# A change to a kernel

A Trainium2 kernel in raw Bass. Each change is traced through the code before it is run; then its result is given, and at the end why.

## The inputs

From the reference program:

~~~python
kernel_name = 'mk_gnn_preln_d4_gnn_r8_56a604'
~~~

The reference program's inputs, by name, type and shape:

~~~text
x: float32 [384, 512]
src: int32 [12672]
dst: int32 [12672]
edge_attr_128: float32 [12672, 128]
edge_type_2: int32 [12672]
L0_gnn_Wq: float32 [512, 512]
L0_gnn_Wk: float32 [512, 512]
L0_gnn_Wv: float32 [512, 512]
L0_gnn_bq: float32 [512]
L0_gnn_bk: float32 [512]
L0_gnn_bv: float32 [512]
L1_gnn_basis1: float32 [30, 512, 512]
L1_gnn_att1: float32 [2, 30]
L1_gnn_gate_w1: float32 [2, 512, 1]
L1_gnn_root1: float32 [512, 512]
L1_gnn_bias1: float32 [512]
L1_gnn_basis2: float32 [30, 512, 512]
L1_gnn_att2: float32 [2, 30]
L1_gnn_gate_w2: float32 [2, 512, 1]
L1_gnn_root2: float32 [512, 512]
L1_gnn_bias2: float32 [512]
L2_gnn_W1: float32 [512, 1024]
L2_gnn_att_src1: float32 [8, 128]
L2_gnn_att_dst1: float32 [8, 128]
L2_gnn_b1: float32 [1024]
L2_gnn_W2: float32 [1024, 512]
L2_gnn_att_src2: float32 [8, 64]
L2_gnn_att_dst2: float32 [8, 64]
L2_gnn_b2: float32 [512]
L3_gnn_W1: float32 [512, 640]
L3_gnn_b1: float32 [512]
L3_gnn_W2: float32 [512, 512]
L3_gnn_b2: float32 [512]
L3_gnn_W_ih: float32 [1536, 512]
L3_gnn_W_hh: float32 [1536, 512]
L3_gnn_b_ih: float32 [1536]
L3_gnn_b_hh: float32 [1536]
L3_gnn_gamma: float32 [512]
L3_gnn_beta: float32 [512]
L3_gnn_run_mean: float32 [512]
L3_gnn_run_var: float32 [512]
~~~

## The kernel

This version passes the check below. Parts that the changes do not touch are left out, as marked.

~~~python
from contextlib import ExitStack
import concourse.bass as bass
import concourse.mybir as mybir
from concourse.alu_op_type import AluOpType as ALU
ACT = mybir.ActivationFunctionType
AX_X = mybir.AxisListType.X
F32 = mybir.dt.float32
F32R = mybir.dt.float32r
BF16 = mybir.dt.bfloat16
F16 = mybir.dt.float16
I32 = mybir.dt.int32
P = 128
N = 384
NT = N // P
F = 512
FC = F // P
E = 12672
ET = E // P
ED = 128
HEADS = 8
D0 = F // HEADS
BASES = 30
REL = 2
LN_EPS = 1e-5
BN_EPS = 1e-5
SLOPE = 0.2
FAR = -1e30
C1, C2 = 128, 64
HALF = F // 2
SLOT = 2048
GR = 64
PJ = BASES // 2
PM = 3
TB = PJ // PM
PB = HALF // GR * TB
PS, DS = 4, 4
DB = BASES // 2
EB = 3
SR, VR = 6, 8
NB = 6
BW = N // NB
SLACK = 400
KEY = 1024
LB = 9
WIN = 128
LW = 27
STEP = 105
PAD = 12
LAG = 3
XR, AHEAD = 6, 3
LC = 3
LU = 6
def blocks_of(t):
    per = E // NB
    return [m for m in range(NB) if P * t - SLACK < per * (m + 1) and P * (t + 1) + SLACK > per * m]
VISITS = [(t, m) for t in range(ET) for m in blocks_of(t)]
FIRST = [min(v for v, (t, b) in enumerate(VISITS) if b == m) for m in range(NB)]
LAST = [max(v for v, (t, b) in enumerate(VISITS) if b == m) for m in range(NB)]
PLAIN = [sum(1 for u in range(v + 1) if u not in LAST) for v in range(len(VISITS))]
UPTO = [max(v for v, (u, b) in enumerate(VISITS) if u == t) + 1 for t in range(ET)]
def build(nc, a, out):
    with ExitStack() as ctx:
        def sb(name, shape, dt=F32):
            return ctx.enter_context(nc.sbuf_tensor(name, shape, dt))
        def sem(name):
            return ctx.enter_context(nc.semaphore(name))
        ps = ctx.enter_context(nc.psum_tensor("ps", [P, 8, 512], F32))
# ... lines 68 to 72 left out
        def w_rows(l, r, c):
            return w_mix[l][:, (r * FC + c) * F:(r * FC + c + 1) * F]
        with nc.sbuf_tensor("node_head", [P, 7168], F32), nc.sbuf_tensor("gxr", [P, 2, NT, F], F32R) as gxr:
# ... lines 76 to 93 left out
        iota32 = sb("iota32", [P, N])
# ... lines 95 to 98 left out
        dstw_f = sb("dstw_f", [P, ET])
        outside = sb("outside", [P, 1])
        outside_i = sb("outside_i", [P, 1], I32)
        zero = sb("zero", [P, 2], BF16)
        mixc = sb("mixc", [P, 2, BASES, REL])
# ... lines 104 to 126 left out
        C = [C1, C2]
# ... lines 128 to 156 left out
        agg = mixm[:, 0:1536].rearrange("p (t n) -> p t n", t=NT)
        aggT = mixm[:, 1536:3072].rearrange("p (c n) -> p c n", c=FC)
        ls_exp = mixm[:, 4096:5632].rearrange("p (t n) -> p t n", t=NT)
        mT = mixm[:, 4096:5632].rearrange("p (c n) -> p c n", c=FC)
        bn_rows = mixm[:, 5632:6656].rearrange("p (a n) -> p a n", a=2)
        gh = node[:, 0:4608].rearrange("p (t n) -> p t n", t=NT)
        got = node[:, 4608:9216].rearrange("p (q n) -> p q n", q=LB)
        ea = node[:, 9216:10368].rearrange("p (m n) -> p m n", m=LB // LC)
        tmp = node[:, 4608:9216].rearrange("p (q n) -> p q n", q=LB)
        idx = sb("idx", [P, LB // LC, LC], I32)
        bn = sb("bn", [P, 5, FC])
        bn_ve = sb("bn_ve", [P, FC])
        bn_y0 = sb("bn_y0", [P, FC])
        bn_y1 = sb("bn_y1", [P, FC])
        bn_s = sb("bn_s", [P, 2, FC])
        with nc.sbuf_tensor("early", [P, 1472], F32) as early:
            src_f, v_f, typ0, start_f, lo_f, hi_f = (early[:, ET * n:ET * (n + 1)] for n in range(6))
            edge_i = early[:, 6 * ET:9 * ET].bitcast(I32).rearrange("p (e n) -> p e n", e=3)
            keys = early[:, 9 * ET:9 * ET + N].bitcast(F16).rearrange("p (e n) -> p e n", e=2)
            v7 = early[:, 9 * ET + N:9 * ET + N + NT * D0].rearrange("p (t n) -> p t n", t=NT)
# ... lines 177 to 181 left out
        with nc.sbuf_tensor("mats", [P, 4, NT, N], F32) as mats:
            cnt, cntT = mats[:, 0], mats[:, 1]
        with nc.sbuf_tensor("mats_head", [P, 2, NT, N], F32), nc.sbuf_tensor("counts", [P, 2, NT, N], F32R) as counts:
# ... lines 185 to 191 left out
        zs = mixm[:, 3072:3584]
        sq = mixm[:, 6656:6656 + 2 * 3 * WIN].rearrange("p (k e n) -> p k e n", k=2, e=3)
        oh_w = oh_r[:].rearrange("p k (e n) -> p k e n", e=3)
        nodes_dram = nc.dram_tensor("nodes_scratch", (N, F), F32, kind="Internal").ap()
        ld_x, ld_edge, ld_l0, ld_mixc, ld_l1 = (sem(f"ld_{n}") for n in ("x", "edge", "l0", "mixc", "l1"))
        ld_wvm, ld_row0 = sem("ld_wvm"), sem("ld_row0")
        ld_sp = sem("ld_sp")
# ... lines 199 to 249 left out
        place_ok = sem("place_ok")
        x2_ok = sem("x2_ok")
        ld_ga = [sem("ld_ga0"), sem("ld_ga1")]
        ld_gaT = [sem("ld_gaT0"), sem("ld_gaT1")]
        ld_gaa = sem("ld_gaa")
        ld_gab = sem("ld_gab")
        ld_l3 = sem("ld_l3")
        ld_ih = sem("ld_ih")
        ld_b3 = sem("ld_b3")
        ld_ea = [sem(f"ld_ea{m}") for m in range(LB // LC)]
        ld_got = [sem(f"ld_got{q}") for q in range(LB)]
        set_ok = sem("set_ok")
        av_mm = sem("av_mm")
        av_ok = sem("av_ok")
        wa_mm = sem("wa_mm")
        wa_ok = sem("wa_ok")
        aT_mm = sem("aT_mm")
        aT_ok = sem("aT_ok")
        aT_lo_ok = sem("aT_lo_ok")
# ... lines 269 to 301 left out
        lo_ok = sem("lo_ok")
        sq_ok = sem("sq_ok")
        ow_ok = sem("ow_ok")
        z_ok = sem("z_ok")
        z_used = sem("z_used")
        scat = sem("scat")
        agg_v = sem("agg_v")
        aggT_mm = sem("aggT_mm")
# ... lines 310 to 322 left out
        def bank3(b, w):
            return bank[b][:, 0:NT * w].rearrange("p (t n) -> p t n", t=NT)
        def cols(t):
            return slice(t * P, (t + 1) * P)
        YB = [5, 0, 4, 5, 0, 4, 5, 0]
        OB = [1, 2, 3]
        HX = [(0, 0, 1), (1, 0, 2), (2, 0, 3), (0, 1, 2), (1, 1, 3), (2, 1, 2)]
        HX_AS = [[2, 1, 2, 1, 2, 1, 2, 1], [3] * HEADS]
        HX_PV = [[4, 4, 4], [4, 4]]
# ... lines 332 to 336 left out
        HB = [[0, 4, 5, 1] if s == 2 else [0, 1, 2, 3] for s in range(5)]
        GB = [1, 2, 3, 1, 2, 3, 1, 2, 3]
        HALVES = [slice(0, HALF), slice(HALF, F)]
        GK = [(2 + k) % 8 for k in range(12)]
        GI = {(t, e): 3 * t + e + 1 + (e == 2 and t == NT - 1) for t in range(NT) for e in range(3)}
        GP = [(t, c) for t in range(NT) for c in (HALVES if t == NT - 1 else [slice(0, F)])]
        block = ctx.enter_context(nc.Block())
        @block.sync
        def _(sp):
            sp.dma_start(edge_i[:], a["edge"]).then_inc(ld_edge, 16)
            sp.dma_start(x[:], a["x"]).then_inc(ld_x, 16)
            sp.dma_start(wqkv, a["wqkv"]).then_inc(ld_l0, 16)
            sp.dma_start(bqk[:], a["bqk"]).then_inc(ld_l0, 16)
            sp.dma_start(pairc[:], a["pairc"]).then_inc(ld_sp, 16)
            def load_p(b):
                if b >= PS:
                    sp.wait_ge(p_used, b - PS + 1)
                sp.dma_start(ring_p[:, b % PS, :], a["basis_p"][b]).then_inc(ld_p[b % PS], 16)
# ... lines 355 to 357 left out
                load_p(b)
            sp.dma_start(gw[:], a["gw"]).then_inc(ld_l1, 16)
            sp.dma_start(rows[:, 1:3], a["rows"][1:3].partition_broadcast(P)).then_inc(ld_l1, 16)
            for b in range(PS, 10):
                load_p(b)
            sp.dma_start(roots, a["roots"]).then_inc(ld_l1, 16)
            for b in range(10, 2 * PB):
                load_p(b)
            sp.wait_ge(rg_mm, NT)
            for g in range(2):
                sp.dma_start(ga_a[g][:, :, :], a["ga_a"][:, HEADS * g:HEADS * g + HEADS // (g + 1)]).then_inc(ld_gaa, 16)
            sp.dma_start(ga_wT[0], a["ga_w1T"]).then_inc(ld_gaT[0], 16)
            sp.dma_start(w1b[:], a["w1b"]).then_inc(ld_l3, 16)
            sp.dma_start(bn[:], a["bn"]).then_inc(ld_l3, 16)
            sp.wait_ge(p_used, 2 * PB)
            sp.dma_start(ga_w[0], a["ga_w1"]).then_inc(ld_ga[0], 16)
            sp.dma_start(ga_b, a["ga_b"].partition_broadcast(P)).then_inc(ld_gab, 16)
            sp.dma_start(b1, a["b1"].partition_broadcast(P)).then_inc(ld_l3, 16)
            sp.wait_ge(mix_done, 4 * BASES + 2 * LU)
# ... lines 377 to 385 left out
            sp.wait_ge(pv_used, 2 * HEADS)
            sp.dma_start(w_ih, a["w_ih"]).then_inc(ld_ih, 16)
            sp.dma_start(b_ih, a["b_ih"].partition_broadcast(P)).then_inc(ld_b3, 16)
            def edges(i, first):
                for m in range(LB // LC):
                    if not first:
                        sp.wait_ge(sum_ok, i * LB + (LC * m - LB + LC))
                    at = bass.ds(i * (LB // LC) + m, 1)
                    sp.dma_start(ea[:, m:m + 1, :], a["edge_attr"][:, at, :]).then_inc(ld_ea[m], 16)
                    sp.dma_start(idx[:, m:m + 1, :], a["src_idx"][:, at, :]).then_inc(ld_ea[m], 16)
            edges(0, True)
            sp.wait_ge(pn_ok, NT)
            sp.dma_start(nodes_dram.rearrange("(t p) n -> p t n", p=P), agg).then_inc(pn_st, 16)
            for i in range(1, ET // LB):
                edges(i, False)
            for n, (t, c) in enumerate(GP):
                sp.wait_ge(out_ok, n + 1)
                sp.dma_start(out[:, t, c], x[:, t, c]).then_inc(out_sem, 16)
            sp.wait_ge(out_sem, 16 * len(GP))
        @block.gpsimd
        def _(pool):
            nc.gpsimd.iota(iota32[:], [[1, N]], base=0, channel_multiplier=0,
                           allow_small_or_imprecise_dtypes=True)
            nc.gpsimd.iota(keys, [[KEY, 2], [1, N]], base=0, channel_multiplier=0,
                           allow_small_or_imprecise_dtypes=True)
            for f, end in ((lo_f, 0), (hi_f, 1)):
                t = 0
                while t < ET:
                    edge = min(blocks_of(t)) if end == 0 else max(blocks_of(t)) + 1
                    u = t
                    while u < ET and edge == (min(blocks_of(u)) if end == 0 else max(blocks_of(u)) + 1):
                        u += 1
                    nc.gpsimd.memset(f[:, t:u], float(BW * edge))
                    t = u
            for w in range(0, ET, LW):
# ... lines 421 to 423 left out
            def load_d(k):
                if k >= DS:
                    pool.wait_ge(mix_done, 4 * (k - DS) + 4)
                pool.dma_start(ring_d[:, k % DS, :], a["basis_d"][k]).then_inc(ld_d[k % DS], 16)
            pool.wait_ge(ld_x, 16)
            pool.dma_start(rows[:, 0], a["rows"][0].partition_broadcast(P)).then_inc(ld_row0, 16)
            pool.dma_start(mixc[:], a["mixc"].partition_broadcast(P)).then_inc(ld_mixc, 16)
            pool.wait_ge(ld_l0, 32)
            for k in range(DS):
                load_d(k)
            pool.wait_ge(ld_sp, 16)
            pool.wait_ge(place_ok, 1)
            for l in range(2):
                for j in range(PJ):
# ... lines 438 to 441 left out
            for k in range(DS, 2 * DB):
                load_d(k)
            for n in range(2 * HEADS):
                pool.wait_ge(exg_ok, n + 1)
                hd = n % HEADS
                nc.gpsimd.tensor_tensor(ex[hd % XR], ex[hd % XR], cnt, ALU.mult).then_inc(pg_ok, 1)
            pool.wait_ge(pn_st, 16)
            def gathers(i, first):
                for q in range(LB):
                    if q % LC == 0:
                        pool.wait_ge(ld_ea[q // LC], i * 32 + 32)
                    if not first:
                        pool.wait_ge(lo_ok, i * LB + (q - LB + 1))
                    nc.gpsimd.indirect_dma_start(
                        out=got[:, q, :], out_offset=None, in_=nodes_dram,
                        in_offset=bass.IndirectOffsetOnAxis(ap=idx[:, q // LC, q % LC:q % LC + 1], axis=0)
                    ).then_inc(ld_got[q], 16)
            gathers(0, True)
            for i in range(1, ET // LB):
                gathers(i, False)
        @block.scalar
        def _(act):
            def ln_act(s, before=None):
                act.wait_ge(ln_var, s + 1)
                nc.scalar.activation(lnv[:], ve[:], ACT.Ln).then_inc(s_step, 1)
                act.wait_ge(s_step, (s if before is None else before) + 1)
                nc.scalar.activation(y0[:], lnv[:], ACT.Exp, scale=-0.5).then_inc(ln_y, 1)
                act.wait_ge(ln_scale, s + 1)
                for t in (0, 2):
                    nc.scalar.activation(h[:, t, :], x[:, t, :], ACT.Relu, bias=nbias[:, t:t + 1],
                                         scale=rstd[:, t:t + 1]).then_inc(h_ok, 1)
            def hT_act(s):
                for c in (1, 3):
                    act.wait_ge(hT_mm, FC * s + c + 1)
                    nc.scalar.copy(hT[:, c, :], bank[HB[s][c]][:, 0:N]).then_inc(hT_s, 1)
            def rows_out(n):
                act.wait_ge(p_used, TB * (n + 1))
                l, q = divmod(n, HALF // 64)
                for r in range(REL):
                    to = w_rows(l, r, q // 2)[64 * (q % 2):64 * (q % 2) + 64, :]
                    nc.scalar.copy(to, bank[6 + n % 2][64 * r:64 * r + 64, :]).then_inc(w_cp, 1)
            def relational_act(l):
# ... lines 484 to 488 left out
                for r in range(REL):
                    for t in range(NT):
                        nc.scalar.activation(gx_hi[:, t, :], h[:, t, :], ACT.Identity,
                                             scale=gate[:, t, r:r + 1]).then_inc(gx_hi_ok, 1)
                    for g in range(r * FC, (r + 1) * FC):
                        act.wait_ge(yT_mm, REL * FC * l + g + 1)
# ... lines 495 to 500 left out
            for e, t_ in enumerate((qT, kT)):
                both = slice(D0 * e, D0 * (e + 1))
                nc.scalar.activation(t_, bank[0][both, 0:N], ACT.Identity, bias=bqk[both, :]).then_inc(qk_ok, 1)
            act.wait_ge(l0_mm, 3)
            nc.scalar.activation(mean, bank[3][:, 0:F - D0], ACT.Identity, scale=1.0 / N).then_inc(mean_ok, 1)
            def block_out(m):
                act.wait_ge(blk_mm, m + 1)
                half = slice(BW * (m % 2), BW * (m % 2) + BW)
                for e, cT in enumerate((c1T, c0T)):
                    nc.scalar.copy(cT[half, m // 2, :], bank[4 + m % 2][BW * e:BW * (e + 1), 0:N]).then_inc(blk_cp, 1)
# ... lines 511 to 521 left out
            for t in range(NT):
                act.wait_ge(sc_ok, t + 1)
                nc.scalar.activation(att[:, t, :], att[:, t, :], ACT.Exp, bias=smax[:, t:t + 1],
                                     scale=float(D0) ** -0.5, accum_out=ssum[:, t:t + 1]).then_inc(ex_ok, 1)
            act.wait_ge(deg_mm, 1)
            nc.scalar.copy(deg_row[:], bank[5][:, 0:N]).then_inc(deg_ok, 1)
# ... lines 528 to 538 left out
            def attention_act(g):
# ... lines 540 to 544 left out
                def hx_out(n):
                    t, part, b = HX[n]
                    act.wait_ge(hx_mm, 2 * NT * g + n + 1)
                    nc.scalar.copy(hx[g][:, t, part * heads:(part + 1) * heads, 0:nh],
                                   bank[b][:, 0:heads * nh].rearrange("p (h n) -> p h n", h=heads)).then_inc(hx_ok, 1)
# ... lines 550 to 554 left out
                def low(hd):
                    n = g * HEADS + hd
                    act.wait_ge(rb_mm, 2 * n + 2)
                    if g or hd >= XR:
                        act.wait_ge(pv_mm, g * HEADS + max(hd - XR + 1, 0))
                    for t in range(NT):
                        nc.scalar.activation(ex[hd % XR][:, t, :], bank[6 + hd % 2][:, 0:N], ACT.Identity,
                                             bias=as02[:, t, hd:hd + 1]).then_inc(low_ok, 1)
                low(0)
                low(1)
                for hd in range(HEADS):
                    act.wait_ge(lr_ok, g * HEADS + hd + 1)
                    nc.scalar.activation(ex[hd % XR], ex[hd % XR], ACT.Exp).then_inc(exg_ok, 1)
                    if g == 0 and hd < NT:
                        hx_out(NT + hd)
                    if g == 1 and hd in (0, 3):
                        hx_out(NT + 1 + hd // 3)
                    if hd + 2 < HEADS:
                        low(hd + 2)
            def staged(n, b):
                act.wait_ge(av_mm, n + 1)
                nc.scalar.copy((waT[0], waT[1][:, 0:F], waT[1][:, F:2 * F])[n], bank[b][0:40, :]).then_inc(av_ok, 1)
            def folded(g, b):
                act.wait_ge(wa_mm, g + 1)
                kc = FC * (g + 1)
                nc.scalar.copy(wa[g][:], bank[b][:, 0:kc * 40].rearrange("p (c n) -> p c n", c=kc)).then_inc(wa_ok, 1)
# ... lines 581 to 594 left out
            act.wait_ge(s_step, 5)
            nc.scalar.activation(bn_y0[:], bn_y0[:], ACT.Exp, scale=-0.5).then_inc(bn_y, 1)
            act.wait_ge(ls_max, 1)
            for t in range(NT):
                ins = nc.scalar.activation(ls_exp[:, t, :], o_ga[1][:, t, :], ACT.Exp, bias=lmax[:, t:t + 1],
                                           accum_out=lsum[:, t:t + 1])
            ins.then_inc(s_step, 1)
            act.wait_ge(s_step, 6)
            nc.scalar.activation(lsum[:], lsum[:], ACT.Ln).then_inc(ls_sum, 1)
            def window_out(w):
                act.wait_ge(scat, min((w + 1) * LW, ET))
                if w:
                    act.wait_ge(z_used, w)
                nc.scalar.copy(zs, bank[7][:, :]).then_inc(z_ok, 1)
            def squares(k):
                if k >= 2:
                    act.wait_ge(ow_ok, k - 1)
                for e in range(3):
                    ins = nc.scalar.activation(sq[:, k % 2, e, :], iota32[:, 0:WIN], ACT.Square,
                                               bias=dstw_f[:, 3 * k + e:3 * k + e + 1], scale=-1.0)
                ins.then_inc(sq_ok, 1)
            def marks(k):
                act.wait_ge(sq_ok, k + 1)
                if k >= 3:
                    act.wait_ge(scat, 3 * (k - 2))
                nc.scalar.activation(oh_w[:, k % 3], sq[:, k % 2], ACT.Relu, bias=ones[:, 0:1], scale=-1.0
                                     ).then_inc(ow_ok, 1)
            def upper(i, q, first):
                act.wait_ge(sum_ok, i * LB + (q + 1))
                if not (first and q < 3):
                    act.wait_ge(scat, i * LB + (q - 2))
                nc.scalar.activation(m_hi[:, q % 3, :], got[:, q, :], ACT.Relu).then_inc(hi_ok, 1)
            def upper_all():
                for q in range(LB):
                    upper(0, q, True)
                with act.Fori(1, ET // LB) as i:
                    for q in range(LB):
                        upper(i, q, False)
            def upper_windows():
                squares(0)
                squares(1)
                marks(0)
                marks(1)
                for t in range(ET):
                    if t > LW and t % LW == 2:
                        window_out(t // LW - 1)
                    upper(t // LB, t % LB, t < LB)
                    k = t // 3 + 1
                    if t % 3 == 0 and 2 <= k < ET // 3:
                        squares(k)
                    if t % 3 == 1 and 2 <= k < ET // 3:
                        marks(k)
                window_out((ET - 1) // LW)
            strays = act.value_load(outside_i[0:1, 0:1])
            with act.If(strays > 0):
                upper_all()
            with act.Else():
                upper_windows()
            act.wait_ge(sums_ok, 1)
            for c in (1, 3):
                nc.scalar.copy(aggT[:, c, :], bank[c][:, PAD:PAD + N]).then_inc(aggT_s, 1)
            nc.scalar.preload_act_table_set("sigmoid_and_others")
            def update_gate(t):
                act.wait_ge(gz_v, t + 1)
                nc.scalar.activation(gz[:, t % 2], gz[:, t % 2], ACT.Sigmoid).then_inc(gz_s, 1)
            def reset_gate(n):
                t, c = GP[n]
                act.wait_ge(gr_v, n + 1)
                nc.scalar.activation(gr[:, t % 2, c], gr[:, t % 2, c], ACT.Sigmoid).then_inc(gr_s, 1)
            def candidate(n):
                t, c = GP[n]
                act.wait_ge(gn_v, n + 1)
                nc.scalar.activation(gn[:, t % 2, c], gn[:, t % 2, c], ACT.Tanh).then_inc(gn_s, 1)
# ... lines 668 to 676 left out
        def _(dve):
            steps = [0]
            def link(ins):
                steps[0] += 1
                ins.then_inc(v_step, 1)
                dve.wait_ge(v_step, steps[0])
            def ln_vec(s, fill=(), ready=None):
                for t in range(NT):
                    if ready is not None:
                        ready(t)
                    ins = nc.vector.bn_stats(stats[:, t, :], x[:, t, :])
                link(ins)
                for t in range(NT):
                    ins = nc.vector.bn_aggr(mv[:, t, :], stats[:, t, :])
                ln_rest(s, ins, fill)
# ... lines 692 to 706 left out
            def hT_vec(s):
                for c in (0, 2):
                    dve.wait_ge(hT_mm, FC * s + c + 1)
                    nc.vector.tensor_copy(hT[:, c, :], bank[HB[s][c]][:, 0:N]).then_inc(hT_v, 1)
            flat = mixc[:].rearrange("p l b r -> p (l b) r")
            def mix(u):
# ... lines 713 to 716 left out
                for r in range(REL):
                    acc = w_mix[layer][:, (r * FC + 2) * F:(r * FC + 4) * F]
                    scale = flat[:, u:u + 1, r]
                    if b == 0:
                        nc.vector.tensor_scalar(acc, basis, scale, None, ALU.mult).then_inc(mix_done, 1)
                    else:
                        dve.wait_ge(mix_done, 2 * u + r - 1)
# ... lines 724 to 738 left out
            def gated(l, r):
                for t in range(NT):
                    dve.wait_ge(gx_hi_ok, NT * (REL * l + r) + t + 1)
                    nc.vector.scalar_tensor_tensor(out=gx_lo[:, t, :], in0=h[:, t, :], scalar=gate[:, t, r:r + 1],
                                                   in1=gx_hi[:, t, :].bitcast(F32), op0=ALU.mult,
                                                   op1=ALU.subtract).then_inc(gx_ok, 1)
# ... lines 745 to 783 left out
            nc.vector.reduce_sum(hsum[:], hT[:], AX_X).then_inc(hsum_ok, 1)
            def make_s(k, at):
                nc.vector.tensor_scalar(oh_s[:, k, :], keys[:, 0, :], src_f[:, at], None, ALU.is_equal)
            def make_d(k, m, at):
                nc.vector.tensor_scalar(oh_d[:, k], keys[:, :, BW * m:BW * (m + 1)], v_f[:, at], None,
                                        ALU.is_equal).then_inc(oh_ok, 1)
            def visited(v):
                if v in LAST:
                    dve.wait_ge(blk_mm, LAST.index(v) + 1)
                else:
                    dve.wait_ge(oh_used, PLAIN[v])
# ... lines 795 to 815 left out
            def both_types(k):
                dve.wait_ge(blk_cp, 4 * (k + 1))
                nc.vector.tensor_tensor(cntT[:, k, :], c0T[:, k, :].bitcast(F32),
                                        c1T[:, k, :].bitcast(F32), ALU.add).then_inc(cntT_ok, 1)
# ... lines 820 to 891 left out
            def add_second(t):
                dve.wait_ge(rg_mm, NT + t + 1)
                nc.vector.tensor_tensor(x[:, t, :], x[:, t, :], bank[OB[t]], ALU.add).then_inc(x2_ok, 1)
                dve.wait_ge(x2_ok, t + 1)
# ... lines 896 to 929 left out
                def leaky(hd):
                    n = done + hd
                    dve.wait_ge(rb_mm, 2 * n + 1)
                    for t in range(NT):
                        dve.wait_ge(low_ok, NT * n + t + 1)
                        ins = nc.vector.scalar_tensor_tensor(
                            out=ex[hd % XR][:, t, :], in0=bank[4 + hd % 2][:, 0:N], scalar=acols[:, t, hd:hd + 1],
                            in1=ex[hd % XR][:, t, :], op0=ALU.add, op1=ALU.max)
                    ins.then_inc(lr_ok, 1)
# ... lines 939 to 951 left out
                def residual(k):
                    at = slice(2 * C2 * k, 2 * C2 * (k + 1))
                    dve.wait_ge(pv_used, HEADS + 2 * k + 2)
                    link(nc.vector.tensor_tensor(x[:, :, at], x[:, :, at], o_ga[1][:, :, at], ALU.add))
                    for t in range(NT):
                        ins = nc.vector.bn_stats(part_stats[:, t, k, :], x[:, t, at])
                    return ins
# ... lines 959 to 998 left out
            def edge_sum(i, q):
                dve.wait_ge(ld_got[q], i * 16 + 16)
                dve.wait_ge(pre_mm, i * LB + (q + 1))
                nc.vector.tensor_tensor(got[:, q, :], got[:, q, :], bank[4 + q % 3], ALU.add).then_inc(sum_ok, 1)
# ... lines 1003 to 1031 left out
            def lower(i, q):
                dve.wait_ge(hi_ok, i * LB + (q + 1))
                nc.vector.scalar_tensor_tensor(out=m_lo[:, q % 3, :], in0=got[:, q % LB, :], scalar=0.0,
                                               in1=m_hi[:, q % 3, :].bitcast(F32), op0=ALU.max,
                                               op1=ALU.subtract).then_inc(lo_ok, 1)
            def messages(i, first, width):
                for q in range(LB):
                    if not (first and q < LAG):
                        edge_sum(i, q)
                    if not (first and q < 3):
                        dve.wait_ge(scat, i * LB + (q - 2))
                    if width == N:
                        nc.vector.tensor_scalar(oh_r[:, q % 3, :], iota32[:],
                                                dst_f[:, bass.ds(i * LB + q, 1)], None, ALU.is_equal)
                    if not (first and q < 1):
                        lower(i, q - 1)
            with dve.If(strays > 0):
                messages(0, True, N)
                with dve.Fori(1, ET // LB) as i:
                    messages(i, False, N)
            with dve.Else():
                for i in range(ET // LB):
                    messages(i, i == 0, WIN)
            lower(ET // LB - 1, LB - 1)
            dve.wait_ge(sums_ok, 1)
# ... lines 1057 to 1063 left out
            def update_sum(t):
                dve.wait_ge(gi_mm, GI[t, 0])
                nc.vector.tensor_tensor(gz[:, t % 2], bank[GK[GI[t, 0]]], gh[:, t, F:2 * F], ALU.add).then_inc(gz_v, 1)
            def reset_sum(n):
                t, c = GP[n]
                dve.wait_ge(gi_mm, GI[t, 1] + n - t)
                nc.vector.tensor_tensor(gr[:, t % 2, c], bank[GK[GI[t, 1] + n - t]][:, c], gh[:, t, c], ALU.add).then_inc(gr_v, 1)
            def update_used(t):
                dve.wait_ge(gz_s, t + 1)
                link(nc.vector.tensor_tensor(gd[:, t % 2], gz[:, t % 2], h[:, t, :], ALU.mult))
                nc.vector.tensor_tensor(x[:, t, :], x[:, t, :], gd[:, t % 2], ALU.add)
                return nc.vector.scalar_tensor_tensor(out=gz[:, t % 2], in0=gz[:, t % 2], scalar=1.0,
                                                      in1=bn_rows[:, 0, :], op0=ALU.subtract, op1=ALU.mult)
            def reset_used(n):
                t, c = GP[n]
                dve.wait_ge(gr_s, n + 1)
                link(nc.vector.tensor_tensor(gr[:, t % 2, c], gr[:, t % 2, c], gh[:, t, 2 * F:3 * F][:, c], ALU.mult))
                return nc.vector.tensor_tensor(gr[:, t % 2, c], gr[:, t % 2, c], b_ih[:, 2 * F:3 * F][:, c], ALU.add)
            def candidate_sum(n):
                t, c = GP[n]
                dve.wait_ge(gi_mm, GI[t, 2] + n - t)
                nc.vector.tensor_tensor(gn[:, t % 2, c], bank[GK[GI[t, 2] + n - t]][:, c], gr[:, t % 2, c], ALU.add
                                        ).then_inc(gn_v, 1)
            def blend(n):
                t, c = GP[n]
                dve.wait_ge(gn_s, n + 1)
                link(nc.vector.tensor_tensor(gn[:, t % 2, c], gn[:, t % 2, c], gz[:, t % 2, c], ALU.mult))
                nc.vector.tensor_tensor(x[:, t, c], x[:, t, c], gn[:, t % 2, c], ALU.subtract).then_inc(out_ok, 1)
# ... lines 1092 to 1109 left out
        def _(pe):
            def chain(o, pairs, first=True, last=True):
                for n, (l, r) in enumerate(pairs):
                    ins = nc.tensor.matmul(o, l, r, start=first and n == 0, stop=last and n == len(pairs) - 1)
                return ins
            def transpose_h(s, ready):
                for t in range(NT):
                    ready(t)
                    for c in range(FC):
                        ins = nc.tensor.transpose(bank[HB[s][c]][:, cols(t)], h[:, t, cols(c)], ident[:])
                        if t == NT - 1:
                            ins.then_inc(hT_mm, 1)
            def normalised(s):
                def ready(t):
                    if t == 1:
                        pe.wait_ge(h_v, s + 1)
                    else:
                        pe.wait_ge(h_ok, 2 * s + 1 + t // 2)
                return ready
            folds = [(0, 0, j, 4) for j in range(HEADS)] + [(1, half, j, 6 + half) for half in range(2) for j in range(FC)]
            def attention_vectors(count):
                for g, half, j, b in folds[:count]:
                    if j == 0:
                        pe.wait_ge(ld_gaT[g], 16)
                        pe.wait_ge(ld_gaa, 32)
                    ins = nc.tensor.matmul(bank[b][0:40, :], ga_a[g][:, j, :], ga_wT[g][:, j, half * F:(half + 1) * F],
                                           start=j == 0, stop=j == HEADS // (g + 1) - 1)
                    if j == HEADS // (g + 1) - 1:
                        ins.then_inc(av_mm, 1)
                del folds[:count]
            def fold(g, b):
                pe.wait_ge(av_ok, 2 * g + 1)
                for c in range(FC * (g + 1)):
                    ins = nc.tensor.transpose(bank[b][:, 40 * c:40 * (c + 1)], waT[g][:, cols(c)], ident[0:40, 0:40])
                ins.then_inc(wa_mm, 1)
            def mix_rows(b):
                n = b // TB
                if b % PB == 0:
                    pe.wait_ge(sp_ok, b // PB + 1)
                if b % TB == 0 and n >= 2:
                    pe.wait_ge(w_cp, REL * (n - 1))
                pe.wait_ge(ld_p[b % PS], 16 * (b // PS + 1))
                for m in range(PM):
                    j = b % TB * PM + m
                    ins = nc.tensor.matmul(bank[6 + n % 2], spread[:, b // PB, j].rearrange("p r n -> p (r n)"),
                                           ring_p[:, b % PS, m * F:(m + 1) * F], start=j == 0, stop=j == PJ - 1)
                ins.then_inc(p_used, 1)
# ... lines 1157 to 1163 left out
                def from_root(t):
                    chain(bank[OB[t]], [(hT[:, c, cols(t)], roots[:, l, c, :]) for c in range(FC)], last=False)
# ... lines 1166 to 1183 left out
                def products(c, last=False):
                    for t in range(NT):
                        ins = chain(bank[OB[t]], [(yT[:, r * FC + c, cols(t)], w_rows(l, r, c)) for r in range(REL)],
                                    first=False, last=last)
                        if last:
                            ins.then_inc(rg_mm, 1)
# ... lines 1190 to 1207 left out
            def values():
                for t in range(NT):
                    ins = chain(bank3(2, D0)[:, t, :], [(hT[:, c, cols(t)], wqkv[:, c, 2 * D0:3 * D0])
                                                        for c in range(FC)])
                ins.then_inc(l0_mm, 1)
            def mean_value():
                pe.wait_ge(hsum_ok, 1)
                pe.wait_ge(ld_wvm, 16)
                chain(bank[3][:, 0:F - D0], [(hsum[:, c:c + 1].to_broadcast([P, P]), wvm[:, c, :])
                                             for c in range(FC)]).then_inc(l0_mm, 1)
            def zeros(banks, first):
                for b in banks:
                    ins = nc.tensor.matmul(bank[b], zero[:, 0:1].to_broadcast([P, P]),
                                           zero[:, 0:1].to_broadcast([P, 512]), start=first, stop=not first)
                return ins
            def count(s, k, m, first, last):
                for_s, for_d = oh_s[:, s, :], oh_d[:, k].rearrange("p e n -> p (e n)")
                return nc.tensor.matmul(bank[4 + m % 2][:, 0:N], for_d, for_s, start=first, stop=last)
# ... lines 1226 to 1289 left out
            def attention(g):
# ... lines 1291 to 1307 left out
                def project(count):
                    for n, c in steps[:count]:
                        t, part, b = HX[n]
                        if n >= NT and c == 0:
                            pe.wait_ge(hx_ok, 2 * NT * g + n - 1)
                        ins = nc.tensor.matmul(bank[b][:, 0:w], inT[:, c, cols(t)],
                                               ga_w[g][:, c, part * w:(part + 1) * w],
                                               start=c == 0, stop=c == kc - 1)
                        if c == kc - 1:
                            ins.then_inc(hx_mm, 1)
                    del steps[:count]
# ... lines 1319 to 1336 left out
                def row_terms(hd):
                    n = done + hd
                    if hd >= 2:
                        pe.wait_ge(lr_ok, n - 1)
                    for e in range(2):
                        both = slice(32 * e, 32 * e + 2 * HEADS)
                        if n < 2 and e == 1:
                            pe.wait_ge(av_ok, n + 2)
                        nc.tensor.matmul(bank[4 + 2 * e + hd % 2][:, 0:N],
                                         pick[both, hd:hd + 1].to_broadcast([2 * HEADS, P]),
                                         rT[both, :], start=True, stop=True).then_inc(rb_mm, 1)
# ... lines 1348 to 1393 left out
                chain(bank[4 + t], [(hT[:, c, cols(t)], w1a[:, c, :]) for c in range(FC)]).then_inc(pn_mm, 1)
            pe.wait_ge(bn_ok, 1)
            for e in range(2):
                for c in range(FC):
                    ins = nc.tensor.matmul(bank[(7, 0)[e]][:, cols(c)], bn_s[:, e, c:c + 1].to_broadcast([P, P]),
                                           ident[:], start=True, stop=True)
                ins.then_inc(bnr_mm, 1)
            def edge_part(i, q, first):
                if q % LC == 0:
                    pe.wait_ge(ld_ea[q // LC], i * 32 + 32)
                if not (first and q < 3):
                    pe.wait_ge(sum_ok, i * LB + (q - 2))
                nc.tensor.matmul(bank[4 + q % 3], ea[:, q // LC, cols(q % LC)], w1b[:], start=True, stop=True
                                 ).then_inc(pre_mm, 1)
            for n in range(NT * 3):
                t, gate_ = divmod(n, 3)
                if n >= 3:
                    pe.wait_ge(gh_ok, n - 2)
                if n == NT * 3 - 1:
# ... lines 1413 to 1418 left out
            def scatter_all(i, q):
                pe.wait_ge(lo_ok, i * LB + (q + 1))
                for c in range(FC):
                    for m in (m_hi, m_lo):
                        ins = nc.tensor.matmul(bank[c][:, PAD:PAD + N], m[:, q % 3, cols(c)], oh_r[:, q % 3, :],
                                               start=False, stop=False)
                ins.then_inc(scat, 1)
            def scatter(t):
                if t and t % LW == 0:
                    pe.wait_ge(z_ok, t // LW)
                if t % 3 == 0:
                    pe.wait_ge(ow_ok, t // 3 + 1)
                pe.wait_ge(lo_ok, t + 1)
                for m in (m_hi, m_lo):
                    ins = nc.tensor.matmul(bank[7], oh_w[:, t // 3 % 3, t % 3, :], m[:, t % 3, :],
                                           start=m is m_hi and t % LW == 0,
                                           stop=m is m_lo and (t % LW == LW - 1 or t == ET - 1))
                ins.then_inc(scat, 1)
            def sums_all():
                for q in range(LAG, LB):
                    edge_part(0, q, True)
                    scatter_all(0, q - LAG)
                with pe.Fori(1, ET // LB) as i:
                    for q in range(LB):
                        edge_part(i, q, False)
                        scatter_all(i, q - LAG)
                for q in range(LB - LAG, LB):
                    scatter_all(ET // LB - 1, q)
            def sums_windows():
                def add_window(w):
                    pe.wait_ge(z_ok, w + 1)
                    for c in range(FC):
                        ins = nc.tensor.matmul(bank[c][:, w * STEP:w * STEP + WIN], zs[:, cols(c)], ident[:],
                                               start=False, stop=False)
                    ins.then_inc(z_used, 1)
                for t in range(LAG, ET):
                    edge_part(t // LB, t % LB, t < LB)
                    scatter(t - LAG)
                    if t > LW and t % LW == 7:
                        add_window(t // LW - 1)
                for t in range(ET - LAG, ET):
# ... lines 1460 to 1475 left out
            def gate_sum(k, t, e, cs):
                at = (F, 0, 2 * F)[e]
                if k > 8:
                    pe.wait_ge((gz_v, gr_v, gn_v)[k - 9], 1)
                for c in range(FC):
                    if k == 1:
                        pe.wait_ge(mT_ok, c + 1)
                    ins = nc.tensor.matmul(bank[GK[k]][:, cs], mT[:, c, cols(t)],
                                           w_ih[:, c, at + cs.start:at + cs.stop], start=c == 0, stop=c == FC - 1)
                ins.then_inc(gi_mm, 1)
            for t in range(NT):
# ... lines 1487 to 1491 left out
def kernel(**inputs):
    import numpy as np
    import concourse.bacc as bacc
    from concourse.bass_utils import run_bass_kernel_spmd
    def get(name):
        return np.asarray(inputs[name])
    def chunks(w):
        return w.reshape(-1, P, w.shape[1]).transpose(1, 0, 2)
    def by_rows(basis):
        return basis.reshape(TB, PM, 2, HALF // GR, GR, F).transpose(3, 0, 2, 4, 1, 5).reshape(PB, P, PM * F)
    def by_pairs(basis):
        return basis.reshape(DB, 2, 2, P, F).transpose(0, 3, 1, 2, 4).reshape(DB, P, SLOT)
    basis = [get("L1_gnn_basis1"), get("L1_gnn_basis2")]
    att = np.stack([get("L1_gnn_att1"), get("L1_gnn_att2")]).reshape(2, REL, PJ, 2)
    fold_in = np.zeros((P, HEADS + FC, 40), np.float32)
    for e, n in enumerate(("src", "dst")):
        one, two = get(f"L2_gnn_att_{n}1"), get(f"L2_gnn_att_{n}2")
        for hd in range(HEADS):
            fold_in[:, hd, 32 * e + hd] = one[hd]
            fold_in[C2 * (hd % 2):C2 * (hd % 2) + C2, HEADS + hd // 2, 32 * e + hd] = two[hd]
    lay = {
        "x": chunks(get("x")),
        "edge": np.stack([get(n).reshape(ET, P).T for n in ("src", "dst", "edge_type_2")], axis=1),
        "wqkv": chunks(np.concatenate([get(f"L0_gnn_W{n}")[:, F - D0:] for n in "qkv"], axis=1)),
        "bqk": np.concatenate([get("L0_gnn_bq")[F - D0:], get("L0_gnn_bk")[F - D0:]])[:, None],
        "wvm": chunks(get("L0_gnn_Wv")[:, :F - D0]),
        "rows": np.stack([get("L0_gnn_bv"), get("L1_gnn_bias1"), get("L1_gnn_bias2")]),
        "mixc": np.stack([get("L1_gnn_att1").T, get("L1_gnn_att2").T]),
        "gw": np.stack([get(f"L1_gnn_gate_w{l}")[:, :, 0].reshape(REL, FC, P).transpose(2, 1, 0) for l in (1, 2)], axis=1),
        "roots": np.stack([chunks(get("L1_gnn_root1")), chunks(get("L1_gnn_root2"))], axis=1),
        "pairc": np.repeat(att.transpose(3, 0, 2, 1), GR, axis=0),
        "basis_p": np.concatenate([by_rows(b[:, :HALF]) for b in basis]),
        "basis_d": np.concatenate([by_pairs(b[:, HALF:]) for b in basis]),
        "ga_w1": chunks(get("L2_gnn_W1")),
        "ga_w1T": chunks(get("L2_gnn_W1").T),
        "ga_w2": chunks(get("L2_gnn_W2")),
        "ga_w2T": chunks(get("L2_gnn_W2").T),
        "ga_a": fold_in,
        "ga_b": np.concatenate([get("L2_gnn_b1"), get("L2_gnn_b2")]),
        "edge_attr": get("edge_attr_128").T.reshape(ED, ET // LC, LC * P),
        "src_idx": get("src").reshape(ET // LC, LC, P).transpose(2, 0, 1),
        "w1a": chunks(get("L3_gnn_W1").T[:F]),
        "w1b": get("L3_gnn_W1").T[F:],
        "b1": get("L3_gnn_b1"),
        "w2": chunks(get("L3_gnn_W2").T),
        "w_ih": chunks(get("L3_gnn_W_ih").T),
        "w_hh": chunks(get("L3_gnn_W_hh").T),
        "b_ih": get("L3_gnn_b_ih"),
        "b_hh": get("L3_gnn_b_hh"),
        "bn": np.stack([get(f"L3_gnn_{n}").reshape(FC, P).T for n in ("gamma", "beta", "run_mean", "run_var", "b2")], axis=1),
    }
    nc = bacc.Bacc("TRN2", target_bir_lowering=False, num_devices=1)
    arrays, aps = {}, {}
    for name, v in lay.items():
        v = np.ascontiguousarray(v)
        arrays[f"{name}_dram"] = v
        aps[name] = nc.dram_tensor(f"{name}_dram", v.shape, mybir.dt.from_np(v.dtype), kind="ExternalInput").ap()
    out = nc.dram_tensor("out_dram", (N, F), F32, kind="ExternalOutput").ap()
# ... lines 1550 to 1553 left out
~~~

## The check

Each version is built for the chip and then run in the instruction-level simulator with its race detector on. The run must end, and the outputs must be finite and agree with the reference within bounds. A version can fail by a data race, a semaphore race, a deadlock, NaN or inf, wrong values, a read of memory that it has not written, or a refusal by the build. The simulator fills memory that was never written with NaN and refuses most reads of bytes that still belong to an earlier tile.

## Change 1, to the kernel above

~~~diff
--- before.py
+++ after.py
@@ -163,7 +163,7 @@
         got = node[:, 4608:9216].rearrange("p (q n) -> p q n", q=LB)
         ea = node[:, 9216:10368].rearrange("p (m n) -> p m n", m=LB // LC)
         tmp = node[:, 4608:9216].rearrange("p (q n) -> p q n", q=LB)
-        idx = sb("idx", [P, LB // LC, LC], I32)
+        idx = sb("idx", [P, ET], I32)
         bn = sb("bn", [P, 5, FC])
         bn_ve = sb("bn_ve", [P, FC])
         bn_y0 = sb("bn_y0", [P, FC])
@@ -256,6 +256,7 @@
         ld_l3 = sem("ld_l3")
         ld_ih = sem("ld_ih")
         ld_b3 = sem("ld_b3")
+        ld_idx = sem("ld_idx")
         ld_ea = [sem(f"ld_ea{m}") for m in range(LB // LC)]
         ld_got = [sem(f"ld_got{q}") for q in range(LB)]
         set_ok = sem("set_ok")
@@ -364,6 +365,7 @@
             for b in range(10, 2 * PB):
                 load_p(b)
             sp.wait_ge(rg_mm, NT)
+            sp.dma_start(idx[:], a["edge"][:, 0, :]).then_inc(ld_idx, 16)
             for g in range(2):
                 sp.dma_start(ga_a[g][:, :, :], a["ga_a"][:, HEADS * g:HEADS * g + HEADS // (g + 1)]).then_inc(ld_gaa, 16)
             sp.dma_start(ga_wT[0], a["ga_w1T"]).then_inc(ld_gaT[0], 16)
@@ -392,7 +394,6 @@
                         sp.wait_ge(sum_ok, i * LB + (LC * m - LB + LC))
                     at = bass.ds(i * (LB // LC) + m, 1)
                     sp.dma_start(ea[:, m:m + 1, :], a["edge_attr"][:, at, :]).then_inc(ld_ea[m], 16)
-                    sp.dma_start(idx[:, m:m + 1, :], a["src_idx"][:, at, :]).then_inc(ld_ea[m], 16)
             edges(0, True)
             sp.wait_ge(pn_ok, NT)
             sp.dma_start(nodes_dram.rearrange("(t p) n -> p t n", p=P), agg).then_inc(pn_st, 16)
@@ -448,14 +449,13 @@
             pool.wait_ge(pn_st, 16)
             def gathers(i, first):
                 for q in range(LB):
-                    if q % LC == 0:
-                        pool.wait_ge(ld_ea[q // LC], i * 32 + 32)
                     if not first:
                         pool.wait_ge(lo_ok, i * LB + (q - LB + 1))
                     nc.gpsimd.indirect_dma_start(
                         out=got[:, q, :], out_offset=None, in_=nodes_dram,
-                        in_offset=bass.IndirectOffsetOnAxis(ap=idx[:, q // LC, q % LC:q % LC + 1], axis=0)
+                        in_offset=bass.IndirectOffsetOnAxis(ap=idx[:, i * LB + q:i * LB + q + 1], axis=0)
                     ).then_inc(ld_got[q], 16)
+            pool.wait_ge(ld_idx, 16)
             gathers(0, True)
             for i in range(1, ET // LB):
                 gathers(i, False)
@@ -606,15 +606,14 @@
                 if w:
                     act.wait_ge(z_used, w)
                 nc.scalar.copy(zs, bank[7][:, :]).then_inc(z_ok, 1)
-            def squares(k):
+            def square(t):
+                k = t // 3
                 if k >= 2:
                     act.wait_ge(ow_ok, k - 1)
-                for e in range(3):
-                    ins = nc.scalar.activation(sq[:, k % 2, e, :], iota32[:, 0:WIN], ACT.Square,
-                                               bias=dstw_f[:, 3 * k + e:3 * k + e + 1], scale=-1.0)
-                ins.then_inc(sq_ok, 1)
+                nc.scalar.activation(sq[:, k % 2, t % 3, :], iota32[:, 0:WIN], ACT.Square,
+                                     bias=dstw_f[:, t:t + 1], scale=-1.0).then_inc(sq_ok, 1)
             def marks(k):
-                act.wait_ge(sq_ok, k + 1)
+                act.wait_ge(sq_ok, 3 * k + 3)
                 if k >= 3:
                     act.wait_ge(scat, 3 * (k - 2))
                 nc.scalar.activation(oh_w[:, k % 3], sq[:, k % 2], ACT.Relu, bias=ones[:, 0:1], scale=-1.0
@@ -631,19 +630,18 @@
                     for q in range(LB):
                         upper(i, q, False)
             def upper_windows():
-                squares(0)
-                squares(1)
+                for t in range(6):
+                    square(t)
                 marks(0)
                 marks(1)
                 for t in range(ET):
+                    if t and t % 3 == 0 and 2 <= t // 3 + 1 < ET // 3:
+                        marks(t // 3 + 1)
                     if t > LW and t % LW == 2:
                         window_out(t // LW - 1)
                     upper(t // LB, t % LB, t < LB)
-                    k = t // 3 + 1
-                    if t % 3 == 0 and 2 <= k < ET // 3:
-                        squares(k)
-                    if t % 3 == 1 and 2 <= k < ET // 3:
-                        marks(k)
+                    if t + 6 < ET:
+                        square(t + 6)
                 window_out((ET - 1) // LW)
             strays = act.value_load(outside_i[0:1, 0:1])
             with act.If(strays > 0):
@@ -1038,9 +1036,11 @@
                 for q in range(LB):
                     if not (first and q < LAG):
                         edge_sum(i, q)
-                    if not (first and q < 3):
-                        dve.wait_ge(scat, i * LB + (q - 2))
+                    if width == WIN and not (first and q < 4):
+                        dve.wait_ge(scat, i * LB + (q - 3))
                     if width == N:
+                        if not (first and q < 3):
+                            dve.wait_ge(scat, i * LB + (q - 2))
                         nc.vector.tensor_scalar(oh_r[:, q % 3, :], iota32[:],
                                                 dst_f[:, bass.ds(i * LB + q, 1)], None, ALU.is_equal)
                     if not (first and q < 1):
@@ -1400,7 +1400,7 @@
                 ins.then_inc(bnr_mm, 1)
             def edge_part(i, q, first):
                 if q % LC == 0:
-                    pe.wait_ge(ld_ea[q // LC], i * 32 + 32)
+                    pe.wait_ge(ld_ea[q // LC], i * 16 + 16)
                 if not (first and q < 3):
                     pe.wait_ge(sum_ok, i * LB + (q - 2))
                 nc.tensor.matmul(bank[4 + q % 3], ea[:, q // LC, cols(q % LC)], w1b[:], start=True, stop=True
@@ -1529,7 +1529,6 @@
         "ga_a": fold_in,
         "ga_b": np.concatenate([get("L2_gnn_b1"), get("L2_gnn_b2")]),
         "edge_attr": get("edge_attr_128").T.reshape(ED, ET // LC, LC * P),
-        "src_idx": get("src").reshape(ET // LC, LC, P).transpose(2, 0, 1),
         "w1a": chunks(get("L3_gnn_W1").T[:F]),
         "w1b": get("L3_gnn_W1").T[F:],
         "b1": get("L3_gnn_b1"),
~~~

### Trace

1. The diff, hunk by hunk:
   - `idx` goes from `[P, 3, 3]` to `[P, ET]` I32, 36 to 396 bytes per partition.
   - A new semaphore `ld_idx`.
   - SP issues one load of `idx` from `a["edge"][:, 0, :]` after `rg_mm`.
   - `edges` drops the per-block `idx` load, so `ld_ea[m]` rises by 16 per trip.
   - Pool drops the `ld_ea` wait, gains one `ld_idx` wait, and indexes `idx` by `i * LB + q`.
   - `squares(k)` becomes `square(t)`, with one `sq_ok` each; `marks(k)` waits `3 * k + 3`.
   - `upper_windows` is re-timed.
   - In `messages`, the `scat` wait for width WIN becomes `q - 3`; width N keeps `q - 2`.
   - `edge_part` waits `i * 16 + 16`.
   - The host array `src_idx` goes.

2. Does `idx` still hold the same numbers? Old: element `[p, g, l]` is src[(3g + l) * 128 + p]. New: `get(n).reshape(ET, P).T` with src first gives `[p, t]` = src[128t + p]. With t = 3g + l these agree. `edge_i` is a view bitcast to I32 and is loaded from the same `a["edge"]`, so the dtype needs no cast on SP. Source `[128, 99]` matches destination `[128, 99]`.

3. Could the new `idx` load hit bytes another tensor still uses? `idx` is opened through `sb`, on the outer stack, before the `early` scope, and stays open. Its address is not shared with a scoped tensor opened after it. It is written once and never reloaded, so the old write-after-read on `idx` disappears. Space grows by 360 bytes per partition; the total cannot be formed because many allocations are left out. One semaphore is added; the full count is not visible.

4. Is each gather's offset ready? `pool.wait_ge(ld_idx, 16)` precedes `gathers(0, True)`, and the only increment is the one DMA; 16 is its full count, so all data has landed. The largest column is 10 * 9 + 8 = 98, inside 99. The operand remains `[P, 1]`. `i` here comes from a Python `range`, so the slice is static.

5. What did the removed Pool wait also order? For i = 0, `got` lies over `tmp`. SP waits `pv_used` 16, issues `edges(0, True)`, waits `pn_ok`, then stores `nodes_dram` with `pn_st`. Pool still waits `pn_st` 16, and that DMA was issued after those SP waits, so the same predecessors hold. For i = 1, q = 0, Pool waits `lo_ok` 1: `lower` of tile 0 is finished, and it waited `hi_ok` 1, so ACT's read of `got[0]` is finished too. For i = 10, q = 8 the value is 90, meaning tile 89, the previous owner of slot 8. Reuse of `got` never leaned on `ld_ea`.

6. Is the `ld_ea` count consistent? Trip i leaves 16(i + 1); `edge_part` waits 16 at i = 0, 96 at i = 5, 176 at i = 10. Could two DMAs be in flight on one `ld_ea[m]`? For i = 1, m = 0 SP waits `sum_ok` 3; `edge_sum` of tile 2 waited `pre_mm` 3, and that matmul followed PE's wait for 16. So the earlier load landed, was consumed and its wait was passed before the next increment. No printed reader expects 32 any more.

7. ACT's `sq` ring. The first six squares bring `sq_ok` to 6; `marks(0)` needs 3 and `marks(1)` needs 6. Loop t = 0, 1, 2 issues squares 6, 7, 8 with k = 2, each waiting `ow_ok` 1, met by `marks(0)`, so slot 0 has been read. At t = 3, `marks(2)` waits 9, exactly the squares issued. Middle, t = 48: `marks(17)` waits 54, and squares to index 53 went out by t = 47. Last: t = 92 issues square 98 and t = 93 runs `marks(32)`, waiting 99. At t = 96 the index would be 33 and the condition stops it. Every group from 2 to 32 is marked once, in order. The square operands are a `[P, 1]` fp32 bias and SBUF tiles as before; the writer of `dstw_f` is left out, but the first read is at the same point.

8. Can `marks` before `upper` deadlock? `marks(k)` at t = 3(k - 1) waits `scat` 3(k - 2) = t - 3; at t = 6 that is 3. Those scatters need tiles whose uppers were issued earlier and groups up to k - 3, already marked. `upper(6)` next waits `scat` 4 anyway. Slot k % 3 of `oh_w` last held group k - 3, whose final tile is 3k - 7, so `scat` 3k - 6 is the right value. PE's `scatter(3k)` wants `ow_ok` k + 1, signalled at ACT's t = 3k - 3. At t = 29 `window_out(0)` needs `scat` 27; tile 26 needs `lower(26)`, on DVE's trip 27, with `upper(26)` already issued. No cycle appears; the printed portion of `sums_windows` is unchanged.

9. Does the looser DVE wait expose `m_lo`? At global t, `lower` writes tile t - 1 in slot (t - 1) % 3, replacing tile t - 4, so `scat` t - 3 suffices. At t = 3 slot 2 is fresh; at t = 4 the wait is 1; at t = 9 (q = 0) it is 6 and tile 8 replaces tile 5. `scat` sits on PE's last matmul, and matmuls complete in order.

10. The final `lower(ET // LB - 1, LB - 1)` stands outside the loop. It writes tile 98 over tile 95 and needs `scat` 96, while the last loop wait is now 90 + 8 - 3 = 95. Is that a race? `lower` waits `hi_ok` 99, and `upper(98)` on ACT waits `scat` 90 + 6 = 96 before it runs. Thus `hi_ok` 99 follows `scat` 96, and the missing unit is supplied through ACT.

11. Width N: the nested wait has its old condition and value and precedes the `oh_r` write. `first` is False inside `Fori`, and `i` in the wait is the same register expression.

12. The riskiest access is the last `m_lo` write, closed by `act.wait_ge(scat, i * LB + (q - 2))` in `upper` followed by `hi_ok`. The freed gathers are closed by `lo_ok` and `ld_idx`. What remains is unseen: the SBUF total for 360 bytes, and left-out lines. The forecast is a pass.

Verdict before the run: it passes the check (chance of passing: 88 in 100).

### Result

The version passed the check. It also gave the right result on a Trainium2 chip.

## Why change 1 passed

A near version deadlocked:

~~~text
DeadlockException: Deadlock detected!
simulate(): machine quiescent with 27 timeline(s) still parked — deadlock:
  Core 0: ACT waits for an instruction of its own.
  The program has branches, so an instruction said to be still to come may never run.
  Core 0: ACT is stuck at I-1235 (Activa
~~~

From that version to this one:

~~~diff
--- before.py
+++ after.py
@@ -641,6 +641,6 @@
                         window_out(t // LW - 1)
                     upper(t // LB, t % LB, t < LB)
-                    if 6 <= t + 5 < ET:
-                        square(t + 5)
+                    if t + 6 < ET:
+                        square(t + 6)
                 window_out((ET - 1) // LW)
             strays = act.value_load(outside_i[0:1, 0:1])
~~~

The easiest place to break is ACT waiting on its own queue. `marks(k)` waits `act.wait_ge(sq_ok, 3 * k + 3)`, and only `square` on ACT raises `sq_ok`, by one each. So every square of group k must be issued before `marks(k)`.

The prologue issues squares 0 to 5. Trips t = 0, 1, 2 then run `square(t + 6)`, giving 6, 7 and 8. At t = 3 `marks(2)` waits 9 and 9 have been issued. Later calls repeat this margin of zero: `marks(32)` at t = 93 needs 99, and square 98 went out at t = 92.

The near version ran `square(t + 5)` under `if 6 <= t + 5 < ET`. Trip 0 issued nothing, and trips 1 and 2 issued squares 6 and 7, so the count was 8. `marks(2)` at t = 3 wanted 9, while square 8 stood behind it in that same trip. That fits "ACT waits for an instruction of its own". The stuck I-1235 is likely the activation of `marks(2)`, since the message is cut before naming more. The rule comes from the code; the message confirms the self-wait.

The looser DVE wait is covered by `upper`, which waits `scat` t - 2 for tile t before the `hi_ok` that `lower` needs.

The trace in hindsight. Step 7 decided the case: it counted `sq_ok` 9 against the nine squares issued by t = 2, the exact margin that the near version lost. Step 10 also holds on recount: the last loop wait is 90 + 8 - 3 = 95, and `upper(98)` supplies 90 + 6 = 96.

Step 12 named the last `m_lo` write as riskiest; the near run shows the square order as another place with no slack.

Steps 3, 7 and 8 touched left-out lines: the SBUF and semaphore totals, the writer of `dstw_f`, and part of `sums_windows`. The result settles that the build found room and that this version ran to the right values, on the chip as well.

To carry over. When work that one engine issues in groups is spread over loop trips, and that engine itself waits on the group's count, count the increments issued ahead of each wait in program order, starting at the first trip after the prologue.
